# A change to a kernel

A Trainium2 kernel in Tile for eight cores. Each change is traced through the code before it is run; then its result is given, and at the end why.

## The inputs

From the reference program:

~~~python
kernel_name = 'mk_flamingo_gated_d1_seqx_r4_0ad9af'
~~~

The reference program's inputs, by name, type and shape, before any split over the cores:

~~~text
x: bfloat16 [64, 128, 256]
ctx_1024: bfloat16 [64, 128, 256]
g_xattn: bfloat16 [1]
g_ffn: bfloat16 [1]
L0_xattn_Wq: bfloat16 [256, 256]
L0_xattn_bq: bfloat16 [256]
L0_xattn_Wk: bfloat16 [256, 256]
L0_xattn_bk: bfloat16 [256]
L0_xattn_Wv: bfloat16 [256, 256]
L0_xattn_bv: bfloat16 [256]
L0_xattn_Wo: bfloat16 [256, 256]
L0_xattn_bo: bfloat16 [256]
L0_ffn_router_w1: bfloat16 [256, 128]
L0_ffn_router_w2: bfloat16 [128, 16]
L0_ffn_w1: bfloat16 [16, 256, 512]
L0_ffn_w2: bfloat16 [16, 256, 512]
L0_ffn_w3: bfloat16 [16, 512, 256]
~~~

## The kernel

This version passes the check below.

~~~python
import numpy as np
import concourse.bass as bass
from concourse import mybir
from concourse.libnrt import PhysicalAddress, get_dma_mask_from_physical, logical_to_physical_core_id
BF = mybir.dt.bfloat16
FP16 = mybir.dt.float16
F32 = mybir.dt.float32
ACTF = mybir.ActivationFunctionType
OP = mybir.AluOpType
ET = mybir.EngineType
NB = 8
HB = 4
NE = 16
G = 2
GT = G * 128
CAP = 64
NEG = -3.0e38
def input_shard_spec():
    ax = ("core_a", "core_b", "hbm")
    return {"x": (ax, None, None), "ctx_1024": (ax, None, None)}
def _consts():
    t = np.arange(128, dtype=np.float64)
    inv = 1.0 / 10000.0 ** (np.arange(0, 16, 2) / 16.0)
    r = np.arange(128)
    rr = r % 32
    i = rr % 16
    ang = t[None, :] * inv[i % 8][:, None]
    tab = np.where((rr < 16)[:, None], np.cos(ang), np.sin(ang))
    same = (r[:, None] // 32) == (r[None, :] // 32)
    m = same & ((r[:, None] % 16) == (r[None, :] % 16))
    e = np.eye(128, dtype=np.float32)
    f = np.concatenate([tab, tab * 0.25, m], axis=1).astype(np.float32)
    h = np.concatenate([np.broadcast_to(np.arange(128), (128, 128)), np.broadcast_to(np.arange(1, 65), (128, 64)), r[:, None]], axis=1).astype(np.float32)
    return e, f, h
def kernel(tc, ins, outs):
    nc = tc.nc
    out = outs[0]
    ec, fc, hc = _consts()
    ec_d = nc.inline_tensor(ec, name="econst")
    fc_d = nc.inline_tensor(fc, name="fconst")
    hc_d = nc.inline_tensor(hc, name="hconst")
    with (
        tc.sbuf_pool(name="const", bufs=1) as cp,
        tc.sbuf_pool(name="wts", bufs=1) as wp,
        tc.sbuf_pool(name="io", bufs=1) as iop,
        tc.sbuf_pool(name="work", bufs=2) as wk,
        tc.psum_pool(name="psum", bufs=2) as pp,
    ):
        apc = tc.sbuf_pool(name="attn", bufs=2)
        ap = apc.__enter__()
        BUFS = {"S": 3, "pj": 3, "ov": 2}
        def ps(tag, dt=F32):
            n = 512 if dt == F32 else 1024
            return pp.tile([128, n], dt, name="ps" + tag, tag=tag, bufs=BUFS[tag])
        x_sb = ap.tile([128, NB, 256], BF, name="x_sb", bufs=1)
        c_sb = ap.tile([128, NB, 256], BF, name="c_sb", bufs=1)
        xd, cd = ins["x"], ins["ctx_1024"]
        ect = ap.tile([128, 128], F32, name="ect", bufs=1)
        fct = ap.tile([128, 384], F32, name="fct", bufs=1)
        hct = ap.tile([128, 193], F32, name="hct", bufs=1)
        wn = {nm: ap.tile([128, 2, 256], BF, name=f"wn_{nm}", bufs=1) for nm in "qkvo"}
        rows = ap.tile([1, 4, 256], BF, name="rows", bufs=1)
        gr = cp.tile([1, 2], BF, name="gr")
        def ldx(q, dst, src, b):
            q.dma_start(out=dst[:, b:b + G], in_=src[b:b + G].rearrange("b t d -> t b d"))
        def ldw(q, nm):
            q.dma_start(out=wn[nm][:], in_=ins[f"L0_xattn_W{nm}"][:, :].rearrange("(c p) d -> p c d", p=128))
        nc.sync.dma_start(out=ect[:], in_=ec_d[:, :])
        ldw(nc.scalar, "k")
        ldx(nc.sync, x_sb, xd, 0)
        ldw(nc.scalar, "q")
        ldx(nc.sync, c_sb, cd, 0)
        nc.scalar.dma_start(out=fct[:], in_=fc_d[:, :])
        for j, nm in enumerate(("bq", "bk", "bv", "bo")):
            (nc.scalar if j < 2 else nc.gpsimd).dma_start(out=rows[:, j], in_=ins[f"L0_xattn_{nm}"][:].unsqueeze(0))
        ones_r = cp.tile([1, 128], BF, name="ones_r")
        nc.vector.memset(ones_r[:], 1.0)
        nhalf = cp.tile([128, 2], F32, name="nhalf")
        nc.vector.memset(nhalf[:], -0.5)
        warm = cp.tile([1, 1], F32, name="warm")
        nc.scalar.activation(warm[:], nhalf[0:1, 0:1], ACTF.Tanh)
        ldw(nc.sync, "v")
        ldw(nc.sync, "o")
        nc.gpsimd.dma_start(out=gr[:, 0:1], in_=ins["g_xattn"][:].unsqueeze(0))
        nc.gpsimd.dma_start(out=gr[:, 1:2], in_=ins["g_ffn"][:].unsqueeze(0))
        for b0 in (2, 4, 6):
            ldx(nc.sync, x_sb, xd, b0)
        for b0 in (2, 4, 6):
            ldx(nc.sync, c_sb, cd, b0)
        nc.sync.dma_start(out=hct[:], in_=hc_d[:, :])
        rw1 = cp.tile([128, 2, 128], BF, name="rw1")
        nc.sync.dma_start(out=rw1[:], in_=ins["L0_ffn_router_w1"][:, :].rearrange("(c p) d -> p c d", p=128))
        rw2 = cp.tile([128, 16], BF, name="rw2")
        nc.sync.dma_start(out=rw2[:], in_=ins["L0_ffn_router_w2"][:, :])
        w1s, w2s, w3s = [], [], []
        for e in range(NE):
            a = wp.tile([128, 2, 512], BF, name=f"w1_{e}")
            b = wp.tile([128, 2, 512], BF, name=f"w2_{e}")
            c = wp.tile([128, 4, 256], BF, name=f"w3_{e}")
            nc.sync.dma_start(out=a[:], in_=ins["L0_ffn_w1"][e].rearrange("(c p) f -> p c f", p=128))
            nc.sync.dma_start(out=b[:], in_=ins["L0_ffn_w2"][e].rearrange("(c p) f -> p c f", p=128))
            nc.sync.dma_start(out=c[:], in_=ins["L0_ffn_w3"][e].rearrange("(c p) d -> p c d", p=128))
            w1s.append(a); w2s.append(b); w3s.append(c)
        tabk = fct[:, 0:128]
        tabq = fct[:, 128:256]
        pidx = hct[:, 192:193]
        ident = cp.tile([128, 128], BF, name="ident")
        identh = cp.tile([128, 128], FP16, name="identh")
        mt = cp.tile([128, 128], BF, name="mt")
        itok = cp.tile([128, 128], BF, name="itok")
        iotc = cp.tile([128, 64], BF, name="iotc")
        nc.vector.tensor_copy(ident[:], ect[:])
        def lnstats(srcs):
            n = len(srcs)
            mv = wk.tile([128, 2, 2], F32, name="bmv", tag="bmv", bufs=6)
            rs = wk.tile([128, 2], F32, name="brs", tag="brs", bufs=6)
            ve = wk.tile([128, 2], F32, name="bve", tag="bve", bufs=6)
            for j, src in enumerate(srcs):
                st = wk.tile([128, 6], F32, name="bst", tag="bst", bufs=8)
                nc.vector.bn_stats(st[:], src)
                nc.vector.bn_aggr(mv[:, j], st[:])
            nc.gpsimd.tensor_scalar(ve[:, 0:n], mv[:, 0:n, 1], 1e-5, None, OP.add)
            nc.gpsimd.tensor_tensor(rs[:, 0:n], ve[:, 0:n], nhalf[:, 0:n], OP.pow)
            return mv, rs
        xn = ap.tile([128, NB, 256], FP16, name="xn", bufs=1)
        def xln(grp):
            mv, rs = lnstats([x_sb[:, G * grp + j] for j in range(G)])
            for j in range(G):
                b = G * grp + j
                nc.vector.tensor_scalar(xn[:, b], x_sb[:, b], mv[:, j, 0:1], rs[:, j:j + 1], OP.subtract, OP.mult)
        xln(0)
        nc.vector.tensor_copy(identh[:], ect[:])
        def wtrans(nm):
            t = ps("S", BF)
            v = t[:, 0:512].rearrange("p (c e) -> p c e", c=2)
            for e2 in range(2):
                for dc in range(2):
                    nc.tensor.transpose(v[:, dc, e2 * 128:(e2 + 1) * 128], wn[nm][:, e2, dc * 128:(dc + 1) * 128], ident[:])
            return v
        waug = {}
        for nm in ("k", "q"):
            v = wtrans(nm).rearrange("p c (h i) -> p (c h) i", i=16)
            wa = cp.tile([128, 2, 512], BF, name=f"waug_{nm}")
            wv = wa[:].rearrange("p c (h i) -> p (c h) i", i=32)
            nc.vector.tensor_copy(wv[:, :, 0:16], v)
            nc.scalar.mul(wv[:, :, 16:24], v[:, :, 8:16], -1.0)
            nc.scalar.copy(wv[:, :, 24:32], v[:, :, 0:8])
            waug[nm] = wa
        nc.vector.tensor_copy(mt[:], fct[:, 256:384])
        raug = ap.tile([1, 2, 512], BF, name="raug", bufs=1)
        for j in (1, 0):
            rv = raug[:, j].rearrange("p (h i) -> p h i", i=32)
            sv = rows[:, j].rearrange("p (h i) -> p h i", i=16)
            nc.vector.tensor_copy(rv[:, :, 0:16], sv)
            nc.vector.tensor_scalar(rv[:, :, 16:24], sv[:, :, 8:16], -1.0, None, OP.mult)
            nc.vector.tensor_copy(rv[:, :, 24:32], sv[:, :, 0:8])
        bps = ps("ov")
        for j in (1, 0):
            for m in range(4):
                nc.tensor.matmul(bps[:, 4 * j + m:4 * j + m + 1], lhsT=raug[:, j, m * 128:(m + 1) * 128], rhs=ones_r[:, 0:1], start=True, stop=True)
        bcol = cp.tile([128, 12], F32, name="bcol")
        nc.vector.tensor_copy(bcol[:, 0:8], bps[:, 0:8])
        wvT = cp.tile([128, 2, 256], BF, name="wvT")
        nc.scalar.copy(wvT[:], wtrans("v"))
        woT = cp.tile([128, 2, 256], BF, name="woT")
        wo_ps = wtrans("o")
        bp2 = ps("ov")
        for c in range(2):
            nc.tensor.matmul(bp2[:, 8 + c:9 + c], lhsT=rows[:, 2, c * 128:(c + 1) * 128], rhs=ones_r[:, 0:1], start=True, stop=True)
        nc.tensor.matmul(bp2[:, 10:12], lhsT=ones_r[:], rhs=gr[:], start=True, stop=True)
        nc.vector.tensor_copy(bcol[:, 8:12], bp2[:, 8:12])
        tg = cp.tile([128, 2], F32, name="tg")
        nc.scalar.activation(tg[:], bcol[:, 10:12], ACTF.Tanh)
        nc.scalar.mul(woT[:], wo_ps, tg[:, 0:1])
        bvc = cp.tile([128, 2], BF, name="bvc")
        nc.vector.tensor_copy(bvc[:], bcol[:, 8:10])
        tgbo = cp.tile([1, 256], BF, name="tgbo")
        def late_consts():
            bop = ps("ov")
            for c in range(2):
                nc.tensor.matmul(bop[0:1, 0:256], lhsT=bvc[:, c:c + 1], rhs=woT[:, c], start=(c == 0), stop=(c == 1))
            nc.vector.scalar_tensor_tensor(tgbo[:], rows[:, 3], tg[0:1, 0:1], bop[0:1, 0:256], OP.mult, OP.add)
            nc.gpsimd.memset(v_all[:, :, :, 16:17], 1.0)
        ones64 = cp.tile([64, 128], F32, name="ones64")
        v_all = ap.tile([128, 4, 16, 17], BF, name="v_all", bufs=1)
        rw2p = cp.tile([128, HB, 128], BF, name="rw2p")
        def later_consts():
            nc.gpsimd.tensor_copy(itok[:], hct[:, 0:128])
            nc.gpsimd.tensor_copy(iotc[:], hct[:, 128:192])
            nc.gpsimd.memset(ones64[:], 1.0)
            nc.gpsimd.memset(rw2p[:], 0.0)
            for b in range(HB):
                nc.gpsimd.tensor_copy(rw2p[:, b, 16 * b:16 * b + 16], rw2[:])
        x1 = iop.tile([128, NB, 256], F32, name="x1")
        h16 = iop.tile([128, NB, 256], FP16, name="h16")
        zr = iop.tile([128, NB, 16], F32, name="zr")
        def proj(grp):
            b0 = grp * G
            xnT = ap.tile([128, 2, G, 128], FP16, name="xnT", tag="xnT")
            cT = ap.tile([128, 2, G, 128], BF, name="cT", tag="cT")
            tb = ps("pj", BF)
            tbv = tb[:, 0:512].rearrange("p (c j t) -> p c j t", c=2, j=G)
            for j in range(G):
                for c in range(2):
                    nc.tensor.transpose(tbv[:, c, j], c_sb[:, b0 + j, c * 128:(c + 1) * 128], ident[:])
            nc.vector.tensor_copy(cT[:], tbv)
            t = ps("pj", FP16)
            tv = t[:, 0:512].rearrange("p (c j t) -> p c j t", c=2, j=G)
            for j in range(G):
                for c in range(2):
                    nc.tensor.transpose(tv[:, c, j], xn[:, b0 + j, c * 128:(c + 1) * 128], identh[:])
            nc.scalar.copy(xnT[:], tv)
            qab = ap.tile([128, 4, G, 128], BF, name="qab", tag="qab")
            kab = ap.tile([128, 4, G, 128], BF, name="kab", tag="kab", bufs=1)
            kr = ap.tile([128, 4, G, 128], BF, name="kr", tag="kr")
            for m in range(4):
                for (nm, src, dst, tab, bc) in (("k", cT, kab, tabk, 4), ("q", xnT, qab, tabq, 0)):
                    t = ps("pj")
                    for c in range(2):
                        nc.tensor.matmul(t[:, 0:GT], lhsT=waug[nm][:, c, m * 128:(m + 1) * 128], rhs=src[:, c].rearrange("p b t -> p (b t)"), start=(c == 0), stop=(c == 1))
                    if nm == "k" and m % 2 == 0 and grp > 0:
                        kb = ap.tile([128, G, 128], F32, name="kb", tag="kb", bufs=2)
                        nc.scalar.activation(kb[:].rearrange("p b t -> p (b t)"), t[:, 0:GT], ACTF.Identity, bias=bcol[:, bc + m:bc + m + 1])
                        nc.gpsimd.tensor_tensor(dst[:, m], kb[:], tab.unsqueeze(1).broadcast_to([128, G, 128]), OP.mult)
                        continue
                    nc.vector.scalar_tensor_tensor(dst[:, m], t[:, 0:GT].rearrange("p (b t) -> p b t", b=G), bcol[:, bc + m:bc + m + 1], tab.unsqueeze(1).broadcast_to([128, G, 128]), OP.add, OP.mult)
            for mm in range(2):
                t = ps("pj")
                nc.tensor.matmul(t[:], lhsT=mt[:], rhs=kab[:, 2 * mm:2 * mm + 2].rearrange("p m b t -> p (m b t)"), start=True, stop=True)
                nc.scalar.copy(kr[:, 2 * mm:2 * mm + 2].rearrange("p m b t -> p (m b t)"), t[:])
            t = ps("pj")
            for j in range(G):
                for c in range(2):
                    nc.tensor.matmul(t[:, j * 256:(j + 1) * 256], lhsT=cT[:, c, j], rhs=wvT[:, c], start=(c == 0), stop=(c == 1))
            vb = (b0 % 4)
            nc.scalar.copy(v_all[:, vb:vb + 2, :, 0:16], t[:].rearrange("p (b h i) -> p b h i", b=G, i=16))
            return qab, kr
        def scores(grp, j, qk):
            qab, kr = qk
            pt = ap.tile([128, 4, 4, 128], BF, name="pt", tag="pt")
            for g0 in (0, 2):
                sb2 = [ps("S") for _ in range(2)]
                for m in range(4):
                    for g in range(2):
                        r = 32 * (g0 + g)
                        nc.tensor.matmul(sb2[g][:, m * 128:(m + 1) * 128], lhsT=kr[r:r + 32, m, j], rhs=qab[r:r + 32, m, j], start=True, stop=True)
                for g in range(2):
                    nc.scalar.activation(pt[:, g0 + g].rearrange("p m t -> p (m t)"), sb2[g][:], ACTF.Exp)
            return pt
        def scores_max(grp, j, qk):
            qab, kr = qk
            pt = ap.tile([128, 4, 4, 128], BF, name="pt", tag="pt")
            for g in range(4):
                s = ps("S")
                for m in range(4):
                    nc.tensor.matmul(s[:, m * 128:(m + 1) * 128], lhsT=qab[32 * g:32 * g + 32, m, j], rhs=kr[32 * g:32 * g + 32, m, j], start=True, stop=True)
                mx = wk.tile([128, 4], F32, name="smx", tag="smx", bufs=1)
                nc.vector.tensor_reduce(mx[:], s[:].rearrange("p (m k) -> p m k", m=4), mybir.AxisListType.X, OP.max)
                nc.vector.tensor_scalar(mx[:], mx[:], -1.0, None, OP.mult)
                p = ap.tile([128, 4, 128], BF, name="o", tag="o")
                for m in range(4):
                    nc.scalar.activation(p[:, m], s[:, m * 128:(m + 1) * 128], ACTF.Exp, bias=mx[:, m:m + 1])
                t = ps("pj", BF)
                for m in range(4):
                    nc.tensor.transpose(t[:, m * 128:(m + 1) * 128], p[:, m], ident[:])
                nc.scalar.copy(pt[:, g].rearrange("p m t -> p (m t)"), t[:, 0:512])
            return pt
        def av(b, pt, o):
            a = ps("ov")
            for g in range(4):
                for m in range(4):
                    hh = 4 * m + g
                    nc.tensor.matmul(a[:, hh * 17:hh * 17 + 17], lhsT=pt[:, g, m], rhs=v_all[:, b % 4, hh], start=True, stop=True)
            avv = a[:, 0:272].rearrange("p (h i) -> p h i", i=17)
            nc.vector.reciprocal(zr[:, b].unsqueeze(2), avv[:, :, 16:17])
            nc.vector.tensor_tensor(o[:, b % G].rearrange("p (h i) -> p h i", i=16), avv[:, :, 0:16], zr[:, b].unsqueeze(2).broadcast_to([128, 16, 16]), OP.mult)
        def sa(grp, qk, sc):
            o = ap.tile([128, G, 256], BF, name="o", tag="o")
            for j in range(G):
                av(grp * G + j, sc(grp, j, qk), o)
            return o
        def oproj(grp, o):
            b0 = grp * G
            tb = ps("ov", BF)
            tbv = tb[:, 0:512].rearrange("p (c j t) -> p c j t", c=2, j=G)
            for j in range(G):
                for c in range(2):
                    nc.tensor.transpose(tbv[:, c, j], o[:, j, c * 128:(c + 1) * 128], ident[:])
            oT = ap.tile([128, 2, G, 128], BF, name="oT", tag="oT", bufs=1)
            nc.scalar.copy(oT[:], tbv)
            t = ps("ov")
            for j in range(G):
                tj = t[:, j * 256:(j + 1) * 256]
                nc.tensor.matmul(tj, lhsT=ident[:], rhs=x_sb[:, b0 + j], start=True, stop=False)
                nc.tensor.matmul(tj, lhsT=ones_r[:], rhs=tgbo[:], start=False, stop=False)
                for c in range(2):
                    nc.tensor.matmul(tj, lhsT=oT[:, c, j], rhs=woT[:, c], start=False, stop=(c == 1))
            nc.scalar.copy(x1[:, b0:b0 + G].rearrange("p j d -> p (j d)"), t[:])
            return lnstats([t[:, 0:256], t[:, 256:512]])
        def hln(grp, mvrs, hT):
            b0 = grp * G
            mv, rs = mvrs
            t = ps("ov", FP16)
            tv = t[:, 0:512].rearrange("p (c j t) -> p c j t", c=2, j=G)
            for j in range(G):
                nc.vector.tensor_scalar(h16[:, b0 + j], x1[:, b0 + j], mv[:, j, 0:1], rs[:, j:j + 1], OP.subtract, OP.mult)
                for c in range(2):
                    nc.tensor.transpose(tv[:, c, j], h16[:, b0 + j, c * 128:(c + 1) * 128], identh[:])
            nc.vector.tensor_copy(hT[:, :, b0 % HB:b0 % HB + 2], tv)
        def new_hT():
            return ap.tile([128, 2, HB, 128], FP16, name="hT", tag="hT", bufs=1)
        def router(hT, tag):
            t = ps(tag)
            for c in range(2):
                nc.tensor.matmul(t[:], lhsT=rw1[:, c], rhs=hT[:, c].rearrange("p b t -> p (b t)"), start=(c == 0), stop=(c == 1))
            r2 = ap.tile([128, 512], F32, name="r2", tag="r2", bufs=1)
            nc.scalar.activation(r2[:], t[:], ACTF.Tanh, scale=0.5)
            nc.vector.scalar_tensor_tensor(r2[:], r2[:], 1.0, t[:], OP.add, OP.mult)
            rh = ap.tile([128, HB, 128], BF, name="rh", tag="rh", bufs=1)
            rl = ap.tile([128, HB, 128], BF, name="rl", tag="rl", bufs=1)
            nc.vector.tensor_copy(rh[:].rearrange("p b t -> p (b t)"), r2[:])
            nc.vector.tensor_tensor(rl[:].rearrange("p b t -> p (b t)"), r2[:], rh[:].rearrange("p b t -> p (b t)"), OP.subtract)
            lp = ps(tag)
            n = 0
            for rr in (rh, rl):
                for j in range(HB):
                    nc.tensor.matmul(lp[:, 0:128], lhsT=rw2p[:, j], rhs=rr[:, j], start=(n == 0), stop=(n == 7))
                    n += 1
            L = wk.tile([64, 128], F32, name="L", tag="L", bufs=2)
            nc.vector.tensor_copy(L[:], lp[0:64, 0:128])
            return L
        def topk(half, L, XT, iw):
            m8 = wk.tile([64, 8, 8], F32, name="m8", tag="m8", bufs=1)
            sm = wk.tile([64, 8], F32, name="sm", tag="sm", bufs=1)
            ex = wk.tile([64, 128], F32, name="ex", tag="ex", bufs=1)
            cur = L
            for r in range(8):
                nc.vector.max(m8[:, r], cur[:])
                if r == 0:
                    nc.gpsimd.tensor_scalar(sm[:, 0:1], m8[:, 0, 0:1], -0.5, None, OP.mult)
                    nc.scalar.activation(ex[:], L[:], ACTF.Exp, bias=sm[:, 0:1], scale=0.5, accum_out=sm[:, 1:2])
                nx = wk.tile([64, 128], F32, name="tkw", tag="tkw")
                nc.vector.match_replace(nx[:], m8[:, r], cur[:], NEG)
                cur = nx
            mask = wk.tile([64, 128], F32, name="mask", tag="mask", bufs=1)
            nc.vector.tensor_tensor(mask[:], cur[:], L[:], OP.not_equal)
            cum = wk.tile([64, 128], F32, name="cum", tag="cum", bufs=1)
            nc.vector.tensor_tensor_scan(cum[:], ones64[:], mask[:], 0.0, OP.mult, OP.add)
            pw = wk.tile([64, 2, 128], BF, name="pw", tag="pw", bufs=1)
            nc.vector.tensor_tensor(pw[:, 0], cum[:], mask[:], OP.mult)
            tp = ps("pj", BF)
            nc.tensor.transpose(tp[:, 0:64], pw[:, 0], ident[0:64, 0:64])
            pT = wk.tile([128, NE, HB], BF, name="pT", tag="pT", bufs=1)
            nc.vector.tensor_copy(pT[:], tp[:, 0:64].rearrange("p (b e) -> p e b", b=HB))
            sel = wk.tile([128, NE, HB, CAP], BF, name="sel", tag="sel", bufs=1)
            for ee in range(NE):
                eng = nc.vector
                eng.tensor_tensor(sel[:, ee], iotc[:].unsqueeze(1).broadcast_to([128, HB, CAP]), pT[:, ee].unsqueeze(2).broadcast_to([128, HB, CAP]), OP.is_equal)
            me = wk.tile([64, 128], F32, name="me", tag="me", bufs=1)
            nc.vector.scalar_tensor_tensor(me[:], ex[:], 1.0, mask[:], OP.mult, OP.mult, accum_out=sm[:, 2:3])
            nc.vector.scalar_tensor_tensor(sm[:, 3:4], sm[:, 1:2], 1e-9, sm[:, 2:3], OP.mult, OP.add)
            nc.vector.reciprocal(sm[:, 4:5], sm[:, 3:4])
            nc.vector.tensor_scalar(pw[:, 1], me[:], sm[:, 4:5], tg[0:64, 1:2], OP.mult, OP.mult)
            for eh in range(0, NE, 2):
                for c in range(2):
                    t = ps("pj")
                    tv = t[:].rearrange("p (e b c) -> p e b c", e=2, b=HB)
                    for j in range(HB):
                        nc.tensor.matmul(tv[:, :, j], lhsT=h16[:, half * HB + j, c * 128:(c + 1) * 128], rhs=sel[:, eh:eh + 2, j], start=True, stop=True)
                    if c or half == 0:
                        nc.scalar.copy(XT[:, eh:eh + 2, c], tv)
                    else:
                        nc.vector.tensor_copy(XT[:, eh:eh + 2, c], tv)
            t2 = ps("pj", BF)
            nc.tensor.transpose(t2[:, 0:64], pw[:, 1], ident[0:64, 0:64])
            RW = wk.tile([128, NE, 2, 4], BF, name="RW", tag="RW", bufs=1)
            nc.vector.tensor_copy(RW[:, :, :, 0], pidx.unsqueeze(1).broadcast_to([128, NE, 2]))
            nc.vector.tensor_copy(RW[:, :, :, 1:3], t2[:, 0:64].rearrange("p (bp b2 e) -> p e bp b2", b2=2, e=NE))
            ip = ps("pj")
            ipv = ip[:, 0:128].rearrange("p (j k) -> p j k", k=4)
            for e in range(NE):
                for bp in range(2):
                    nc.tensor.matmul(ipv[:, 2 * e + bp, 0:3], lhsT=sel[:, e, 2 * bp:2 * bp + 2].rearrange("p b c -> p (b c)"), rhs=RW[:, e, bp, 0:3], start=True, stop=True)
            nc.vector.tensor_copy(iw[:, 0], ipv[:, :, 0])
            nc.vector.tensor_copy(iw[0:64, 1], ipv[0:64, :, 1])
            nc.vector.tensor_copy(iw[64:128, 1], ipv[64:128, :, 2])
        def new_xt():
            XT = wk.tile([128, NE, 2, HB, CAP], FP16, name="XT", tag="XT", bufs=1)
            iw = wk.tile([128, 2, 32], F32, name="iw", tag="iw", bufs=1)
            return XT, iw
        def selt(q, iw):
            selT = fpool.tile([128, NE, 128], BF, name="selT", tag="selT", bufs=2)
            for e in range(NE):
                j = 2 * e + q % 2
                nc.vector.tensor_scalar(selT[:, e], itok[:], iw[:, 0, j:j + 1], iw[:, 1, j:j + 1], OP.is_equal, OP.mult)
            return selT
        def ffn(q, XT, selT):
            bp = q % 2
            acc = [ps("ov"), ps("ov")]
            eos = {}
            def combine(es):
                for e in es:
                    for b2 in range(2):
                        nc.tensor.matmul(acc[b2][:, 0:256], lhsT=selT[64 * b2:64 * b2 + 64, e], rhs=eos[e][64 * b2:64 * b2 + 64], start=(e == 0), stop=(e == NE - 1))
            def down(e, a):
                t = ps("pj")
                for f in range(4):
                    nc.tensor.matmul(t[:, 0:256], lhsT=a[:, f], rhs=w3s[e][:, f], start=(f == 0), stop=(f == 3))
                eo = fpool.tile([128, 256], BF, name="eo", tag="eo", bufs=8)
                nc.scalar.copy(eo[:], t[:, 0:256])
                eos[e] = eo
            pend = []
            for e in range(NE):
                g = ps("S"); v = ps("pj")
                for (d, w) in ((g, w1s[e]), (v, w2s[e])):
                    for f in range(4):
                        for k in range(2):
                            nc.tensor.matmul(d[:, f * 128:(f + 1) * 128], lhsT=w[:, k, f * 128:(f + 1) * 128], rhs=XT[:, e, k, 2 * bp:2 * bp + 2].rearrange("p b c -> p (b c)"), start=(k == 0), stop=(k == 1))
                sg = fpool.tile([128, 512], F32, name="sg", tag="sg", bufs=3)
                nc.scalar.activation(sg[:], g[:], ACTF.Silu)
                a = fpool.tile([128, 4, 128], BF, name="a", tag="a", bufs=4)
                nc.vector.tensor_tensor(a[:].rearrange("p f n -> p (f n)"), sg[:], v[:], OP.mult)
                pend.append((e, a))
                if len(pend) > 2:
                    down(*pend.pop(0))
                if e in (7, 11):
                    combine(range(e - 7, e - 3))
            combine(range(8, 12))
            while pend:
                down(*pend.pop(0))
            combine(range(12, 16))
            o = o_sb[:, q]
            for b2 in range(2):
                nc.vector.tensor_tensor(o[:, b2], acc[b2][:, 0:256], x1[:, 2 * q + b2], OP.add)
        def arms():
            for arm in tc.SwitchCoreId([ET.Pool], n=256):
                node = int(arm) // 128
                lg = arm.logical
                rank = lg % 8
                lg0 = (lg - rank) % 128
                phys = [logical_to_physical_core_id(lg0 + r, node, trn_type="TRN2") for r in range(8)]
                masks = [get_dma_mask_from_physical(phys[r], phys[0]) for r in range(8)]
                yield rank, PhysicalAddress.from_phys(phys[0], node_id=node), masks
        def send(q, cc):
            o = o_sb[:, q]
            nc.sync.dma_start(out=out[2 * q:2 * q + 2].rearrange("b t d -> t b d"), in_=o)
            for rank, pa, masks in arms():
                if rank == 0:
                    cc.wait_entry_barrier(synchronizes=[land[q]])
                    if q == 3:
                        tot = sum(bin(masks[r]).count("1") for r in range(1, 8))
                        for h in range(4):
                            cc.wait_inc(cc.sems[h], tot, acquire=[land[h]])
                            for r in range(1, 8):
                                lb = 8 * r + h * 2
                                nc.gpsimd.dma_start(out[lb:lb + 2], land[h, r - 1])
                else:
                    cc.remote_dma(land[q, rank - 1].rearrange("b t d -> t b d"), o, remote_sem=cc.sems[q], pid=pa.pnc, routing_id=pa.rid, dma_engine_mask=masks[rank])
        sc = scores
        qk0 = proj(0)
        late_consts()
        for g in range(1, 4):
            xln(g)
        qk1 = proj(1)
        o0 = sa(0, qk0, sc)
        later_consts()
        qk2 = proj(2)
        m0 = oproj(0, o0)
        o1 = sa(1, qk1, sc)
        hT = new_hT()
        hln(0, m0, hT)
        m1 = oproj(1, o1)
        hln(1, m1, hT)
        qk3 = proj(3)
        L0 = router(hT, "pj")
        XT, iw = new_xt()
        topk(0, L0, XT, iw)
        o2 = sa(2, qk2, sc)
        m2 = oproj(2, o2)
        hT = new_hT()
        hln(2, m2, hT)
        o3 = sa(3, qk3, sc)
        m3 = oproj(3, o3)
        hln(3, m3, hT)
        L1 = router(hT, "ov")
        apc.__exit__(None, None, None)
        with tc.sbuf_pool(name="ffn", bufs=1, reuse_waits="tile") as fpool:
            land = nc.dram_tensor("land", [4, 7, 2, 128, 256], BF)
            o_sb = fpool.tile([128, 4, 2, 256], BF, name="o_sb")
            ffn(0, XT, selt(0, iw))
            sT = selt(1, iw)
            with tc.collective(replica_groups=[list(range(8))], shared_outs=[land[:, :, :, :, :]], sems=4) as cc:
                send(0, cc)
                XT1, iw1 = fpool.tile([128, NE, 2, HB, CAP], FP16, name="XT1", tag="XT1", bufs=1), fpool.tile([128, 2, 32], F32, name="iw1", bufs=1)
                topk(1, L1, XT1, iw1)
                ffn(1, XT, sT)
                send(1, cc)
                ffn(2, XT1, selt(2, iw1))
                send(2, cc)
                ffn(3, XT1, selt(3, iw1))
                send(3, cc)
~~~

## The check

Each version is built for the chip and then run in the instruction-level simulator with its race detector on. The run must end, and the outputs must be finite and agree with the reference within bounds. A version can fail by a data race, a semaphore race, a deadlock, NaN or inf, wrong values, a read of memory that it has not written, or a refusal by the build. The simulator fills memory that was never written with NaN and refuses most reads of bytes that still belong to an earlier tile. Tile gives a tile its slot at its first write; tiles of one tag take their slots in the order in which the code first writes them, while other ready work may be reordered; a deadlock over slots is found when the kernel is built.

## Change 1, to the kernel above

~~~diff
--- before.py
+++ after.py
@@ -48,7 +48,7 @@
     ):
         apc = tc.sbuf_pool(name="attn", bufs=2)
         ap = apc.__enter__()
-        BUFS = {"S": 3, "pj": 3, "ov": 2}
+        BUFS = {"S": 3, "pj": 2, "ov": 2, "tk": 1}
         def ps(tag, dt=F32):
             n = 512 if dt == F32 else 1024
             return pp.tile([128, n], dt, name="ps" + tag, tag=tag, bufs=BUFS[tag])
@@ -181,15 +181,15 @@
                 nc.tensor.matmul(bop[0:1, 0:256], lhsT=bvc[:, c:c + 1], rhs=woT[:, c], start=(c == 0), stop=(c == 1))
             nc.vector.scalar_tensor_tensor(tgbo[:], rows[:, 3], tg[0:1, 0:1], bop[0:1, 0:256], OP.mult, OP.add)
             nc.gpsimd.memset(v_all[:, :, :, 16:17], 1.0)
-        ones64 = cp.tile([64, 128], F32, name="ones64")
+        ones64 = cp.tile([32, 128], F32, name="ones64")
         v_all = ap.tile([128, 4, 16, 17], BF, name="v_all", bufs=1)
-        rw2p = cp.tile([128, HB, 128], BF, name="rw2p")
+        rw2p = cp.tile([128, G, 32], BF, name="rw2p")
         def later_consts():
             nc.gpsimd.tensor_copy(itok[:], hct[:, 0:128])
             nc.gpsimd.tensor_copy(iotc[:], hct[:, 128:192])
             nc.gpsimd.memset(ones64[:], 1.0)
             nc.gpsimd.memset(rw2p[:], 0.0)
-            for b in range(HB):
+            for b in range(G):
                 nc.gpsimd.tensor_copy(rw2p[:, b, 16 * b:16 * b + 16], rw2[:])
         x1 = iop.tile([128, NB, 256], F32, name="x1")
         h16 = iop.tile([128, NB, 256], FP16, name="h16")
@@ -297,7 +297,7 @@
                     nc.tensor.matmul(tj, lhsT=oT[:, c, j], rhs=woT[:, c], start=False, stop=(c == 1))
             nc.scalar.copy(x1[:, b0:b0 + G].rearrange("p j d -> p (j d)"), t[:])
             return lnstats([t[:, 0:256], t[:, 256:512]])
-        def hln(grp, mvrs, hT):
+        def hln(grp, mvrs):
             b0 = grp * G
             mv, rs = mvrs
             t = ps("ov", FP16)
@@ -306,96 +306,97 @@
                 nc.vector.tensor_scalar(h16[:, b0 + j], x1[:, b0 + j], mv[:, j, 0:1], rs[:, j:j + 1], OP.subtract, OP.mult)
                 for c in range(2):
                     nc.tensor.transpose(tv[:, c, j], h16[:, b0 + j, c * 128:(c + 1) * 128], identh[:])
-            nc.vector.tensor_copy(hT[:, :, b0 % HB:b0 % HB + 2], tv)
-        def new_hT():
-            return ap.tile([128, 2, HB, 128], FP16, name="hT", tag="hT", bufs=1)
-        def router(hT, tag):
-            t = ps(tag)
+            hT = ap.tile([128, 2, G, 128], FP16, name="hT", tag="hT", bufs=1)
+            nc.vector.tensor_copy(hT[:], tv)
+            return hT
+        def router(hT):
+            t = ps("tk")
             for c in range(2):
-                nc.tensor.matmul(t[:], lhsT=rw1[:, c], rhs=hT[:, c].rearrange("p b t -> p (b t)"), start=(c == 0), stop=(c == 1))
-            r2 = ap.tile([128, 512], F32, name="r2", tag="r2", bufs=1)
-            nc.scalar.activation(r2[:], t[:], ACTF.Tanh, scale=0.5)
-            nc.vector.scalar_tensor_tensor(r2[:], r2[:], 1.0, t[:], OP.add, OP.mult)
-            rh = ap.tile([128, HB, 128], BF, name="rh", tag="rh", bufs=1)
-            rl = ap.tile([128, HB, 128], BF, name="rl", tag="rl", bufs=1)
+                nc.tensor.matmul(t[:, 0:GT], lhsT=rw1[:, c], rhs=hT[:, c].rearrange("p b t -> p (b t)"), start=(c == 0), stop=(c == 1))
+            r2 = ap.tile([128, GT], F32, name="r2", tag="r2", bufs=1)
+            nc.scalar.activation(r2[:], t[:, 0:GT], ACTF.Tanh, scale=0.5)
+            nc.vector.scalar_tensor_tensor(r2[:], r2[:], 1.0, t[:, 0:GT], OP.add, OP.mult)
+            rh = ap.tile([128, G, 128], BF, name="rh", tag="rh", bufs=1)
+            rl = ap.tile([128, G, 128], BF, name="rl", tag="rl", bufs=1)
             nc.vector.tensor_copy(rh[:].rearrange("p b t -> p (b t)"), r2[:])
             nc.vector.tensor_tensor(rl[:].rearrange("p b t -> p (b t)"), r2[:], rh[:].rearrange("p b t -> p (b t)"), OP.subtract)
-            lp = ps(tag)
+            lp = ps("tk")
             n = 0
             for rr in (rh, rl):
-                for j in range(HB):
-                    nc.tensor.matmul(lp[:, 0:128], lhsT=rw2p[:, j], rhs=rr[:, j], start=(n == 0), stop=(n == 7))
+                for j in range(G):
+                    nc.tensor.matmul(lp[0:32, 0:128], lhsT=rw2p[:, j], rhs=rr[:, j], start=(n == 0), stop=(n == 3))
                     n += 1
-            L = wk.tile([64, 128], F32, name="L", tag="L", bufs=2)
-            nc.vector.tensor_copy(L[:], lp[0:64, 0:128])
-            return L
-        def topk(half, L, XT, iw):
-            m8 = wk.tile([64, 8, 8], F32, name="m8", tag="m8", bufs=1)
-            sm = wk.tile([64, 8], F32, name="sm", tag="sm", bufs=1)
-            ex = wk.tile([64, 128], F32, name="ex", tag="ex", bufs=1)
+            L = wk.tile([32, 128], F32, name="L", tag="L", bufs=4)
+            nc.vector.tensor_copy(L[:], lp[0:32, 0:128])
+            m8 = wk.tile([32, 8, 8], F32, name="m8", tag="m8", bufs=4)
+            sm = wk.tile([32, 8], F32, name="sm", tag="sm", bufs=4)
+            ex = wk.tile([32, 128], F32, name="ex", tag="ex", bufs=4)
+            nc.vector.max(m8[:, 0], L[:])
+            nc.vector.tensor_scalar(sm[:, 0:1], m8[:, 0, 0:1], -0.5, None, OP.mult)
+            nc.scalar.activation(ex[:], L[:], ACTF.Exp, bias=sm[:, 0:1], scale=0.5, accum_out=sm[:, 1:2])
+            return L, m8, sm, ex
+        XTs, iws = {}, {}
+        def topk(q, st):
+            L, m8, sm, ex = st
+            b0 = G * q
             cur = L
             for r in range(8):
-                nc.vector.max(m8[:, r], cur[:])
-                if r == 0:
-                    nc.gpsimd.tensor_scalar(sm[:, 0:1], m8[:, 0, 0:1], -0.5, None, OP.mult)
-                    nc.scalar.activation(ex[:], L[:], ACTF.Exp, bias=sm[:, 0:1], scale=0.5, accum_out=sm[:, 1:2])
-                nx = wk.tile([64, 128], F32, name="tkw", tag="tkw")
+                if r:
+                    nc.vector.max(m8[:, r], cur[:])
+                nx = wk.tile([32, 128], F32, name="tkw", tag="tkw")
                 nc.vector.match_replace(nx[:], m8[:, r], cur[:], NEG)
                 cur = nx
-            mask = wk.tile([64, 128], F32, name="mask", tag="mask", bufs=1)
+                if r % 2:
+                    yield
+            mask = wk.tile([32, 128], F32, name="mask", tag="mask", bufs=1)
             nc.vector.tensor_tensor(mask[:], cur[:], L[:], OP.not_equal)
-            cum = wk.tile([64, 128], F32, name="cum", tag="cum", bufs=1)
+            cum = wk.tile([32, 128], F32, name="cum", tag="cum", bufs=1)
             nc.vector.tensor_tensor_scan(cum[:], ones64[:], mask[:], 0.0, OP.mult, OP.add)
-            pw = wk.tile([64, 2, 128], BF, name="pw", tag="pw", bufs=1)
+            pw = wk.tile([32, 2, 128], BF, name="pw", tag="pw", bufs=1)
             nc.vector.tensor_tensor(pw[:, 0], cum[:], mask[:], OP.mult)
-            tp = ps("pj", BF)
-            nc.tensor.transpose(tp[:, 0:64], pw[:, 0], ident[0:64, 0:64])
-            pT = wk.tile([128, NE, HB], BF, name="pT", tag="pT", bufs=1)
-            nc.vector.tensor_copy(pT[:], tp[:, 0:64].rearrange("p (b e) -> p e b", b=HB))
-            sel = wk.tile([128, NE, HB, CAP], BF, name="sel", tag="sel", bufs=1)
-            for ee in range(NE):
-                eng = nc.vector
-                eng.tensor_tensor(sel[:, ee], iotc[:].unsqueeze(1).broadcast_to([128, HB, CAP]), pT[:, ee].unsqueeze(2).broadcast_to([128, HB, CAP]), OP.is_equal)
-            me = wk.tile([64, 128], F32, name="me", tag="me", bufs=1)
+            me = wk.tile([32, 128], F32, name="me", tag="me", bufs=1)
             nc.vector.scalar_tensor_tensor(me[:], ex[:], 1.0, mask[:], OP.mult, OP.mult, accum_out=sm[:, 2:3])
             nc.vector.scalar_tensor_tensor(sm[:, 3:4], sm[:, 1:2], 1e-9, sm[:, 2:3], OP.mult, OP.add)
             nc.vector.reciprocal(sm[:, 4:5], sm[:, 3:4])
-            nc.vector.tensor_scalar(pw[:, 1], me[:], sm[:, 4:5], tg[0:64, 1:2], OP.mult, OP.mult)
-            for eh in range(0, NE, 2):
-                for c in range(2):
-                    t = ps("pj")
-                    tv = t[:].rearrange("p (e b c) -> p e b c", e=2, b=HB)
-                    for j in range(HB):
-                        nc.tensor.matmul(tv[:, :, j], lhsT=h16[:, half * HB + j, c * 128:(c + 1) * 128], rhs=sel[:, eh:eh + 2, j], start=True, stop=True)
-                    if c or half == 0:
-                        nc.scalar.copy(XT[:, eh:eh + 2, c], tv)
-                    else:
-                        nc.vector.tensor_copy(XT[:, eh:eh + 2, c], tv)
-            t2 = ps("pj", BF)
-            nc.tensor.transpose(t2[:, 0:64], pw[:, 1], ident[0:64, 0:64])
-            RW = wk.tile([128, NE, 2, 4], BF, name="RW", tag="RW", bufs=1)
-            nc.vector.tensor_copy(RW[:, :, :, 0], pidx.unsqueeze(1).broadcast_to([128, NE, 2]))
-            nc.vector.tensor_copy(RW[:, :, :, 1:3], t2[:, 0:64].rearrange("p (bp b2 e) -> p e bp b2", b2=2, e=NE))
-            ip = ps("pj")
-            ipv = ip[:, 0:128].rearrange("p (j k) -> p j k", k=4)
+            nc.vector.tensor_scalar(pw[:, 1], me[:], sm[:, 4:5], tg[0:32, 1:2], OP.mult, OP.mult)
+            tp = ps("tk", BF)
+            for k in range(2):
+                nc.tensor.transpose(tp[:, 32 * k:32 * k + 32], pw[:, k], ident[0:32, 0:32])
+            pT = wk.tile([128, NE, G], BF, name="pT", tag="pT", bufs=1)
+            nc.vector.tensor_copy(pT[:], tp[:, 0:32].rearrange("p (b e) -> p e b", b=G))
+            RW = wk.tile([128, NE, 4], BF, name="RW", tag="RW", bufs=1)
+            nc.vector.tensor_copy(RW[:, :, 0], pidx.broadcast_to([128, NE]))
+            nc.vector.tensor_copy(RW[:, :, 1:3], tp[:, 32:64].rearrange("p (b e) -> p e b", b=G))
+            yield
+            sel = wk.tile([128, NE, G, CAP], BF, name="sel", tag="sel", bufs=1)
+            XT = wk.tile([128, NE, 2, G, CAP], FP16, name="XT", tag="XT", bufs=2)
+            iw = wk.tile([128, 2, NE], F32, name="iw", tag="iw", bufs=2)
+            XTs[q], iws[q] = XT, iw
+            ip = None
+            for e0 in range(0, NE, 4):
+                s4 = sel[:, e0:e0 + 4]
+                nc.vector.tensor_tensor(s4, iotc[:].unsqueeze(1).unsqueeze(1).broadcast_to([128, 4, G, CAP]), pT[:, e0:e0 + 4].unsqueeze(3).broadcast_to([128, 4, G, CAP]), OP.is_equal)
+                for c in range(2):
+                    t = ps("tk")
+                    tv = t[:].rearrange("p (e b c) -> p e b c", e=4, b=G)
+                    for j in range(G):
+                        nc.tensor.matmul(tv[:, :, j], lhsT=h16[:, b0 + j, c * 128:(c + 1) * 128], rhs=s4[:, :, j], start=True, stop=True)
+                    nc.scalar.copy(XT[:, e0:e0 + 4, c], tv)
+                    yield
+            ip = ps("tk")
+            ipv = ip[:, 0:64].rearrange("p (j k) -> p j k", k=4)
             for e in range(NE):
-                for bp in range(2):
-                    nc.tensor.matmul(ipv[:, 2 * e + bp, 0:3], lhsT=sel[:, e, 2 * bp:2 * bp + 2].rearrange("p b c -> p (b c)"), rhs=RW[:, e, bp, 0:3], start=True, stop=True)
+                nc.tensor.matmul(ipv[:, e, 0:3], lhsT=sel[:, e].rearrange("p b c -> p (b c)"), rhs=RW[:, e, 0:3], start=True, stop=True)
             nc.vector.tensor_copy(iw[:, 0], ipv[:, :, 0])
             nc.vector.tensor_copy(iw[0:64, 1], ipv[0:64, :, 1])
             nc.vector.tensor_copy(iw[64:128, 1], ipv[64:128, :, 2])
-        def new_xt():
-            XT = wk.tile([128, NE, 2, HB, CAP], FP16, name="XT", tag="XT", bufs=1)
-            iw = wk.tile([128, 2, 32], F32, name="iw", tag="iw", bufs=1)
-            return XT, iw
-        def selt(q, iw):
+            yield
+        def selt(iw, selT, es):
+            for e in es:
+                nc.vector.tensor_scalar(selT[:, e], itok[:], iw[:, 0, e:e + 1], iw[:, 1, e:e + 1], OP.is_equal, OP.mult)
+        def ffn(q, side):
+            XT, iw = XTs[q], iws[q]
             selT = fpool.tile([128, NE, 128], BF, name="selT", tag="selT", bufs=2)
-            for e in range(NE):
-                j = 2 * e + q % 2
-                nc.vector.tensor_scalar(selT[:, e], itok[:], iw[:, 0, j:j + 1], iw[:, 1, j:j + 1], OP.is_equal, OP.mult)
-            return selT
-        def ffn(q, XT, selT):
-            bp = q % 2
             acc = [ps("ov"), ps("ov")]
             eos = {}
             def combine(es):
@@ -415,7 +416,7 @@
                 for (d, w) in ((g, w1s[e]), (v, w2s[e])):
                     for f in range(4):
                         for k in range(2):
-                            nc.tensor.matmul(d[:, f * 128:(f + 1) * 128], lhsT=w[:, k, f * 128:(f + 1) * 128], rhs=XT[:, e, k, 2 * bp:2 * bp + 2].rearrange("p b c -> p (b c)"), start=(k == 0), stop=(k == 1))
+                            nc.tensor.matmul(d[:, f * 128:(f + 1) * 128], lhsT=w[:, k, f * 128:(f + 1) * 128], rhs=XT[:, e, k].rearrange("p b c -> p (b c)"), start=(k == 0), stop=(k == 1))
                 sg = fpool.tile([128, 512], F32, name="sg", tag="sg", bufs=3)
                 nc.scalar.activation(sg[:], g[:], ACTF.Silu)
                 a = fpool.tile([128, 4, 128], BF, name="a", tag="a", bufs=4)
@@ -423,8 +424,15 @@
                 pend.append((e, a))
                 if len(pend) > 2:
                     down(*pend.pop(0))
+                if e < 8:
+                    selt(iw, selT, (2 * e, 2 * e + 1))
                 if e in (7, 11):
                     combine(range(e - 7, e - 3))
+                if side is not None:
+                    next(side, None)
+            if side is not None:
+                for _ in side:
+                    pass
             combine(range(8, 12))
             while pend:
                 down(*pend.pop(0))
@@ -467,35 +475,28 @@
         qk2 = proj(2)
         m0 = oproj(0, o0)
         o1 = sa(1, qk1, sc)
-        hT = new_hT()
-        hln(0, m0, hT)
+        st0 = router(hln(0, m0))
+        qk3 = proj(3)
         m1 = oproj(1, o1)
-        hln(1, m1, hT)
-        qk3 = proj(3)
-        L0 = router(hT, "pj")
-        XT, iw = new_xt()
-        topk(0, L0, XT, iw)
+        for _ in topk(0, st0):
+            pass
         o2 = sa(2, qk2, sc)
+        st1 = router(hln(1, m1))
         m2 = oproj(2, o2)
-        hT = new_hT()
-        hln(2, m2, hT)
         o3 = sa(3, qk3, sc)
+        st2 = router(hln(2, m2))
         m3 = oproj(3, o3)
-        hln(3, m3, hT)
-        L1 = router(hT, "ov")
+        st3 = router(hln(3, m3))
         apc.__exit__(None, None, None)
         with tc.sbuf_pool(name="ffn", bufs=1, reuse_waits="tile") as fpool:
             land = nc.dram_tensor("land", [4, 7, 2, 128, 256], BF)
             o_sb = fpool.tile([128, 4, 2, 256], BF, name="o_sb")
-            ffn(0, XT, selt(0, iw))
-            sT = selt(1, iw)
+            ffn(0, topk(1, st1))
             with tc.collective(replica_groups=[list(range(8))], shared_outs=[land[:, :, :, :, :]], sems=4) as cc:
                 send(0, cc)
-                XT1, iw1 = fpool.tile([128, NE, 2, HB, CAP], FP16, name="XT1", tag="XT1", bufs=1), fpool.tile([128, 2, 32], F32, name="iw1", bufs=1)
-                topk(1, L1, XT1, iw1)
-                ffn(1, XT, sT)
+                ffn(1, topk(2, st2))
                 send(1, cc)
-                ffn(2, XT1, selt(2, iw1))
+                ffn(2, topk(3, st3))
                 send(2, cc)
-                ffn(3, XT1, selt(3, iw1))
+                ffn(3, None)
                 send(3, cc)
~~~

### Trace

1. The hunks in order.
- PSUM tags become S 3, pj 2, ov 2, tk 1.
- `ones64` becomes [32,128], and `rw2p` becomes [128,2,32] with two block copies.
- `hln` allocates its own `hT` for one pair. `router` works on 256 columns in tag "tk" and returns L, m8, sm, ex (4 slots each).
- `topk` becomes a generator per pair, with XT and iw at 2 slots; sel, RW, pT, pw are halved.
- `selt` fills a selT made in `ffn`, two experts a trip. `ffn` advances `side`.
- The main sequence moves `proj(3)`, `topk(0)` and the routers; topk(1), (2), (3) run inside ffn(0), (1), (2).

2. PSUM banks: 3+2+2+1 = 8, each tile 2 KiB, so they fit exactly. Does pj at 2 starve? In `proj` each tile is consumed by one copy, activation or STT before the next but one is requested. In `ffn` the order is v0, v1, v2, t0, v3, t1. v2 needs the multiply of v0; t0 needs the multiply of v1; neither needs a later pj tile.

3. Can tk with one slot deadlock? In `router`, `t` is read by the Tanh and the STT, both written before the first `lp` matmul. `lp` is freed by the copy into L. In `topk`, `tp` is read by pT and RW before the first `t`; each `t` is freed by `nc.scalar.copy(XT[...], tv)` before the next; `ip` comes last. No router runs while a topk is suspended, because st1 to st3 exist before ffn(0). The acc pair holds both ov banks from the first combine on, and the side requests only tk.

4. Router values. `lhsT=rw2p[:, j]` is [128,32], so the output is `lp[0:32, 0:128]`. The four matmuls have n = 0..3, with start at 0 and stop at 3. Rows are 16b+e, the untouched half being memset zero. `max(m8[:, 0], L[:])` now runs in the router, and `if r:` skips only that trip, so match_replace at r=0 reads written data. Rounds 1 to 7 write m8[:,1..7].

5. Transposes and RW. pw[:,0] and pw[:,1] ([32,128]) go to tp columns 0:32 and 32:64. These are 2-byte writes of even count on 4-byte boundaries, the form the Trainium skill's PSUM page says lands each element at its own address. RW columns 0..2 are written; column 3 is never read, since the matmul uses `0:3`. `ipv` has 16 groups of 4 in ip[:,0:64]; k=1 is batch 0 on partitions 0:64 and k=2 is batch 1 on 64:128. That matches sel's (b c) order.

6. s4 is [128,4,2,64]: three free dims. A `t` is 4·2·64 = 512 fp32, one bank. j=0 and j=1 each use start=True on disjoint columns; the second clears bits but not data, and nothing accumulates. XT[:, e, k] is [128,2,64], flattened to 128 columns for ffn.

7. Generator trips: yields number 4 (r=1,3,5,7), 1, 8 and 1, in total 14. With 16 `next` calls and then a drain loop, XTs[1] is complete before ffn(1) reads it. Last trip: `ffn(3, None)` skips the side.

8. selT: e=0 writes experts 0,1; e=3 writes 6,7; e=7 writes 14,15. Trip 7 runs selt before `combine(range(0, 4))`, so every selT block is written first. By then down has run for 0..5; at e=11 for 0..9. eo8 reuses eo0's slot after that combine.

9. XT and iw slots: XT2 takes XT0's slot, whose last readers are ffn(0)'s matmuls. XT3 takes XT1's slot after ffn(1). L, m8, sm and ex have four slots for four states. tkw alternates two slots, each nx read by the next round before reuse.

10. `proj(3)` moved before oproj(1): it writes v_all at vb=2, over pair 1. `sa(1)` is already written ahead of it, so those reads come first in the dependency order. qab and kr hold pairs 2 and 3 in two slots.

11. Is `pidx` alive? It is a view of hct, a tile in `attn`, and `RW[:, :, 0]` reads it in topk(1..3) after `apc.__exit__`. In allocation order hct would begin at 4096+4096+512+1536 = 10240. In ffn, o_sb would take 0..4096 and selT 4096..12288, so the second selT slot might cover hct, if both pools share a base. The printed lines do not fix addresses.

12. Would that overlap close a cycle? The pool waits per tile, so ffn(1)'s selT would wait for hct's last reader, topk(3)'s RW copy. That copy needs only RW's slot, hence topk(2)'s ip matmuls, hence XT2, hence ffn(0) finished with XT0. ffn(0) uses the first selT slot, and the remaining ffn tiles would begin at 12288. None of these needs ffn(1)'s selT, so there is no cycle, provided the copy may move ahead of send(1). The earlier order already read hct after `selt(1)`. A residual risk remains, because three late reads now replace one.

13. Space: sel falls from 8192 to 4096 bytes; XT stays at 2·8192 = 16384. The fpool loses its 16384-byte XT1. Small L, m8 and ex growth is about 3 KiB, below the saving.

14. Weighing: tags, shapes, indices and slot reuse close. The riskiest access is the late hct read through `pidx`; step 12's chain, ending at ffn(0)'s XT reads, closes it under the layout worked out there, while another layout could yield a slot deadlock. The forecast is that the version passes.

Verdict before the run: it passes the check (chance of passing: 69 in 100).

### Result

The version deadlocked.

~~~text
concourse.bass_interp.DeadlockException: Deadlock detected!
Tile pspj_1409 (needed by I-1418, InstMatmult from kernel.py::419) is waiting for a slot of tag 'pj' of pool 'psum' (bufs=2); all of that tag's slots are held by pspj_1350, pspj_1379.
Tile psS_1445 (needed by I-1447, InstMatmult from kernel.py::419) is waiting for a slot of tag 'S' of pool 'psum' (bufs=3); all of that tag's slots are held by psS_1349, psS_1378, psS_1408.
Tile pstk_2481 (needed by I-2482, InstMatmult from kernel.py::383) is waiting for a slot of tag 'tk' of pool 'psum' (bufs=1); all of that tag's slots are held by pstk_2446.
Tile XT_2443 (needed by I-2449, InstTensorCopy from kernel.py::384) is waiting for a slot of tag 'XT' (without tag= or offset=, a tile's tag is its name) of pool 'work' (bufs=2); all of that tag's slots are held by XT_1564, XT_953.
Tile RW_3284 (needed by I-3285, InstTensorCopy from kernel.py::368) is waiting for a slot of tag 'RW' (without tag= or offset=, a tile's tag is its name) of pool 'work' (bufs=1); all of that tag's slots are held by RW_2408.
If the tiles on a line above must be live at the same time, raise bufs= for their tag or give some of them another tag.
Core 0, ins I-1341, BassTilePoolBoundary (release boundary of pool attn) from kernel.py::490 deadlocked waiting for instruction I-3285, InstTensorCopy from kernel.py::368 to complete in instruction I-1341
Core 0, ins I-1341, BassTilePoolBoundary (release boundary of pool attn) from kernel.py::490 deadlocked waiting for instruction I-5786, BassTileRelease from test.py::544 to start in instruction I-1341
Core 0, ins I-1342, BassTilePoolBoundary (alloc boundary of pool ffn) from kernel.py::491 deadlocked waiting for instruction I-1341, BassTilePoolBoundary (release boundary of pool attn) from kernel.py::490 to start in instruction I-1342
[cut]
~~~

## Trying a fix

The release boundary of attn (I-1341) waits for I-3285, the copy into RW_3284. That copy reads `pidx`, a view of attn's `hct`. The ffn boundary (I-1342) waits for I-1341, so a wait per tile does not bypass it. RW_3284 needs RW_2408, whose readers are topk(2)'s `ip` matmuls. These need the only tk slot behind I-2482 and pstk_2446, drained by I-2449 into XT_2443. XT_2443 waits for XT_953, read by ffn(0), which needs ffn-pool tiles: a cycle. Placing XT in two work slots, with `ffn(2, topk(3, st3))` reading `pidx`, set it off. Step 12 examined only overlapping slots. The message is cut. A repair must end every `hct` read before the boundary. A const copy covers topk(1) to topk(3), at less space than moving `hct`.

~~~diff
--- before.py
+++ after.py
@@ -104,5 +104,5 @@
         tabk = fct[:, 0:128]
         tabq = fct[:, 128:256]
-        pidx = hct[:, 192:193]
+        pidx = cp.tile([128, 1], F32, name="pidx")
         ident = cp.tile([128, 128], BF, name="ident")
         identh = cp.tile([128, 128], FP16, name="identh")
@@ -188,4 +188,5 @@
             nc.gpsimd.tensor_copy(itok[:], hct[:, 0:128])
             nc.gpsimd.tensor_copy(iotc[:], hct[:, 128:192])
+            nc.gpsimd.tensor_copy(pidx[:], hct[:, 192:193])
             nc.gpsimd.memset(ones64[:], 1.0)
             nc.gpsimd.memset(rw2p[:], 0.0)
@@ -366,5 +367,5 @@
             nc.vector.tensor_copy(pT[:], tp[:, 0:32].rearrange("p (b e) -> p e b", b=G))
             RW = wk.tile([128, NE, 4], BF, name="RW", tag="RW", bufs=1)
-            nc.vector.tensor_copy(RW[:, :, 0], pidx.broadcast_to([128, NE]))
+            nc.vector.tensor_copy(RW[:, :, 0], pidx[:].broadcast_to([128, NE]))
             nc.vector.tensor_copy(RW[:, :, 1:3], tp[:, 32:64].rearrange("p (b e) -> p e b", b=G))
             yield
~~~

`later_consts` runs before topk(0), so `hct` is last read before the attn release, and topk(1) to topk(3) read only const and work tiles. ffn(0) can then free XT_953 and the tk chain proceeds. The new tile holds 4 bytes per partition before padding, and the same fp32 values reach RW. The remaining risk is a fault in the reordered slots or values that the deadlock hid; the other late attn reads, recounted, are none, which favours a pass. Chance of passing: 84 in 100.

The patched version passed the check.

The run confirms that moving the column to `cp` cures the cycle; it was not run on a chip. No overlap or part of the change is given up, only a small const tile, and no other printed read needs mending. Two claims are false: `topk` also reads `h16` from `iop` and its `tk` tiles in PSUM, not "only const and work tiles", and "must end every `hct` read" is too strong, since topk(1) read `hct` after the exit in the passing kernel. The link from ffn(0) to the boundary is inferred from the code.

## Why change 1 failed

The deciding rule, from the message, is that a pool's release boundary waits for every user of its tiles, and the alloc boundary of the next pool on its bytes waits for that release. Before change 1 topk(1) also read `hct` late, but its `RW` slot waited only for topk(0), whose readers need no tile of `fpool`. That protected the same read.

On a chip. The build stops while the instructions are being ordered, so no program exists and nothing reaches a chip.

The trace in hindsight. Step 12 went wrong. It traced the real chain, "that copy needs only RW's slot, hence topk(2)'s ip matmuls, hence XT2, hence ffn(0) finished with XT0", then closed it with "None of these needs ffn(1)'s selT, so there is no cycle". It assumed, through step 11's guessed addresses, that only the tile overlapping `hct` waits.

The printed order would have shown the danger: `apc.__exit__` stands before `ffn(0, topk(1, st1))`, ffn(0) writes `selT`, `sg`, `a` and `eo` in `fpool`, and `hct` is still read in topk(3). Step 14 named this read as the riskiest, yet rested on that layout.

Step 2 is incomplete: the multiply that frees `v0` needs `sg` and `a`. Step 3 likewise says the copy frees each `t`, without asking whether its XT slot can come free. The patched version keeps the tag counts and yields of steps 2, 3 and 7 and passes.

To carry over. When a change moves work past a pool's exit, list every later access to that pool's tiles, views included, and follow what each one waits for, data as well as slots: if one needs a step that writes a tile of the next pool on its bytes, the release boundary closes a cycle.
